# A change to a kernel

A Trainium2 kernel in Tile for eight cores. Each change is traced through the code before it is run; then its result is given, and at the end why.

## The inputs

From the reference program:

~~~python
kernel_name = 'mk_recurrent_d1_jaxref_r4_57ef6a'
~~~

The reference program's inputs, by name, type and shape, before any split over the cores:

~~~text
L0_attn_x: bfloat16 [4, 1024, 256]
L0_attn_Wq: bfloat16 [256, 1024]
L0_attn_bq: bfloat16 [1024]
L0_attn_Wkv: bfloat16 [256, 256]
L0_attn_bkv: bfloat16 [256]
L0_attn_Wo: bfloat16 [1024, 256]
L0_ffn_router_w: bfloat16 [256, 8]
L0_ffn_router_b: bfloat16 [8]
L0_ffn_w1: bfloat16 [8, 256, 1024]
L0_ffn_b1: bfloat16 [8, 1024]
L0_ffn_w2: bfloat16 [8, 1024, 256]
L0_ffn_b2: bfloat16 [8, 256]
~~~

## The kernel

This version passes the check below.

~~~python
import math
import numpy as np
import concourse.bass as bass
import concourse.tile as tile
from concourse import mybir
dt = mybir.dt
AF = mybir.ActivationFunctionType
ALU = mybir.AluOpType
AX = mybir.AxisListType
BF, F16, F32, I32, U32 = dt.bfloat16, dt.float16, dt.float32, dt.int32, dt.uint32
T, D, H, HD, E, FF = 1024, 256, 8, 128, 8, 1024
NB = T // 128
CAP = 512
SCALE = 1.0 / math.sqrt(HD)
NEG = -1.0e30
def input_shard_spec():
    return {"L0_attn_x": (("core_a", "core_b"), None, None)}
def _tables():
    pos = np.arange(T, dtype=np.float32)[:, None]
    inv = np.exp(-math.log(10000.0) * np.arange(0, HD, 2, dtype=np.float32) / HD).astype(np.float32)
    ang = pos * inv[None, :]
    pe = np.zeros((T, HD), np.float32)
    pe[:, 0::2] = np.sin(ang)
    pe[:, 1::2] = np.cos(ang)
    pe_k = np.ascontiguousarray((pe * SCALE).T).astype(np.float16)
    own = pe.reshape(NB, 2, 64, HD)
    pe_q = np.stack([own[:, h].reshape(512, HD).T for h in range(2)]).astype(np.float16)
    r = np.arange(128) % 64
    c = np.arange(128)
    mask = np.stack([np.where(c[None, :] > (64 * h + r)[:, None], NEG, 0.0) for h in range(2)]).astype(np.float32)
    return pe_k, np.ascontiguousarray(pe_q), mask
def kernel(tc, ins, outs):
    nc = tc.nc
    out = outs[0]
    x = ins["L0_attn_x"]
    pid = nc.partition_id()
    half = pid % 2
    pe_k_np, pe_q_np, mask_np = _tables()
    pe_k_d = nc.inline_tensor(pe_k_np, name="pe_k_table")
    pe_q_d = nc.inline_tensor(pe_q_np, name="pe_q_table")
    mask_d = nc.inline_tensor(mask_np, name="mask_table")
    with (
        tc.sbuf_pool(name="const", bufs=1) as cp,
        tc.sbuf_pool(name="work", bufs=2) as wp,
        tc.tile_pool(name="dr", bufs=1, space=bass.MemoryType.DRAM) as dp,
        tc.psum_pool(name="ps_s", bufs=2) as ps_s,
        tc.psum_pool(name="ps_t", bufs=1) as ps_t,
        tc.psum_pool(name="ps_a", bufs=3) as ps_a,
    ):
        xk = cp.tile([128, NB, D], BF, name="xk")
        for g in range(2):
            nc.sync.dma_start(out=xk[:, 4 * g:4 * g + 4, :], in_=x[0, 512 * g:512 * g + 512, :].rearrange("(j p) d -> p j d", p=128))
        xo = cp.tile([128, 4, D], BF, name="xo")
        xv = x[0].rearrange("(t q s c) d -> q s c t d", t=4, q=2, s=2)
        for q in range(2):
            nc.sync.dma_start(out=xo[64 * q:64 * q + 64], in_=xv[q, bass.ds(half, 1)].rearrange("s c t d -> (s c) t d"))
        vec = cp.tile([128, 128], BF, name="vec")
        nc.vector.memset(vec[:], 0.0)
        nc.scalar.dma_start(out=vec[0:8, :], in_=ins["L0_attn_bq"][:].rearrange("(a b) -> a b", b=128))
        nc.scalar.dma_start(out=vec[8:10, :], in_=ins["L0_attn_bkv"][:].rearrange("(a b) -> a b", b=128))
        nc.scalar.dma_start(out=vec[10:74, :], in_=ins["L0_ffn_b1"][:, :].rearrange("e (a b) -> (e a) b", b=128))
        nc.scalar.dma_start(out=vec[74:90, :], in_=ins["L0_ffn_b2"][:, :].rearrange("e (a b) -> (e a) b", b=128))
        wkv = cp.tile([128, 2, 256], BF, name="wkv")
        nc.sync.dma_start(out=wkv[:], in_=ins["L0_attn_Wkv"][:, :].rearrange("(k p) n -> p k n", p=128))
        pek = cp.tile([128, T], F16, name="pek")
        nc.sync.dma_start(out=pek[:], in_=pe_k_d[:, :])
        wq = cp.tile([128, 2, 1024], BF, name="wq")
        nc.sync.dma_start(out=wq[:], in_=ins["L0_attn_Wq"][:, :].rearrange("(k p) n -> p k n", p=128))
        peq = cp.tile([128, 512], F16, name="peq")
        nc.sync.dma_start(out=peq[:], in_=pe_q_d[bass.ds(half, 1)].rearrange("s p n -> (s p) n"))
        maskf = cp.tile([128, 128], F32, name="maskf")
        nc.sync.dma_start(out=maskf[:], in_=mask_d[bass.ds(half, 1)].rearrange("s p n -> (s p) n"))
        rw = cp.tile([128, 2, E], BF, name="rw")
        nc.scalar.dma_start(out=rw[:], in_=ins["L0_ffn_router_w"][:, :].rearrange("(k p) e -> p k e", p=128))
        rb = cp.tile([128, E], BF, name="rb")
        nc.scalar.dma_start(out=rb[:], in_=ins["L0_ffn_router_b"][:].partition_broadcast(128))
        wo = cp.tile([128, H, D], BF, name="wo")
        w1 = cp.tile([128, E, 2, FF], BF, name="w1")
        w2 = cp.tile([128, E, 8, D], BF, name="w2")
        nc.sync.dma_start(out=wo[:], in_=ins["L0_attn_Wo"][:, :].rearrange("(h p) n -> p h n", p=128))
        for e in range(E):
            nc.sync.dma_start(out=w1[:, e], in_=ins["L0_ffn_w1"][e].rearrange("(k p) n -> p k n", p=128))
            nc.sync.dma_start(out=w2[:, e], in_=ins["L0_ffn_w2"][e].rearrange("(c p) n -> p c n", p=128))
        id16 = cp.tile([128, 128], F16, name="id16")
        nc.gpsimd.memset(id16[:], 1.0)
        nc.gpsimd.affine_select(out=id16[:], in_=id16[:], pattern=[[-1, 128]], compare_op=ALU.is_equal, fill=0.0, base=0, channel_multiplier=1)
        idb = cp.tile([128, 128], BF, name="idb")
        nc.gpsimd.tensor_copy(out=idb[:], in_=id16[:])
        maskb = cp.tile([128, 128], BF, name="maskb")
        nc.gpsimd.tensor_copy(out=maskb[:], in_=maskf[:])
        ones = cp.tile([128, 128], BF, name="ones")
        nc.gpsimd.memset(ones[:], 1.0)
        tri = cp.tile([128, 128], BF, name="tri")
        nc.gpsimd.affine_select(out=tri[:], in_=ones[:], pattern=[[1, 128]], compare_op=ALU.is_gt, fill=0.0, base=0, channel_multiplier=-1)
        iot = cp.tile([128, CAP], F16, name="iot")
        nc.gpsimd.iota(iot[:], pattern=[[1, CAP]], base=0, channel_multiplier=0, allow_small_or_imprecise_dtypes=True)
        io8 = cp.tile([128, E], F32, name="io8")
        nc.gpsimd.iota(io8[:], pattern=[[1, E]], base=0, channel_multiplier=0, allow_small_or_imprecise_dtypes=True)
        io512 = cp.tile([128, E], F32, name="io512")
        nc.gpsimd.iota(io512[:], pattern=[[CAP, E]], base=0, channel_multiplier=0, allow_small_or_imprecise_dtypes=True)
        mhalf = cp.tile([128, 12], F32, name="mhalf")
        nc.gpsimd.memset(mhalf[:], -0.5)
        nc.scalar.activation(mhalf[:, 0:1], mhalf[:, 0:1], AF.Exp, scale=0.0)
        nc.gpsimd.memset(mhalf[:, 0:1], -0.5)
        mv = cp.tile([128, 12, 2], F32, name="mv")
        rstd = cp.tile([128, 12], F32, name="rstd")
        xn = cp.tile([128, NB, D], F16, name="xn")
        xno = cp.tile([128, 4, D], BF, name="xno")
        def ln_group(src, dst, base):
            for j in range(4):
                st = wp.tile([128, 6], F32, name="st", bufs=4)
                nc.vector.bn_stats(out=st[:], in_=src[:, j, :])
                nc.vector.bn_aggr(out=mv[:, base + j, :], in_=st[:])
            ve = wp.tile([128, 4], F32, name="ve")
            nc.vector.tensor_scalar(out=ve[:], in0=mv[:, base:base + 4, 1], scalar1=1e-5, scalar2=None, op0=ALU.add)
            nc.gpsimd.tensor_tensor(out=rstd[:, base:base + 4], in0=ve[:], in1=mhalf[:, base:base + 4], op=ALU.pow)
            for j in range(4):
                nc.vector.tensor_scalar(out=dst[:, j, :], in0=src[:, j, :], scalar1=mv[:, base + j, 0:1], scalar2=rstd[:, base + j:base + j + 1], op0=ALU.subtract, op1=ALU.mult)
        vps = ps_t.tile([128, 128], BF, name="vps", tag="pt")
        nc.tensor.transpose(vps[:], vec[:], idb[:])
        vt = cp.tile([128, 128], F32, name="vt")
        nc.vector.tensor_copy(out=vt[:], in_=vps[:])
        bks = cp.tile([128, 1], F32, name="bks")
        nc.vector.tensor_scalar(out=bks[:], in0=vt[:, 8:9], scalar1=SCALE, scalar2=None, op0=ALU.mult)
        pekb = pek
        nc.gpsimd.tensor_scalar(out=pekb[:], in0=pek[:], scalar1=bks[:, 0:1], scalar2=1.0, op0=ALU.add, op1=ALU.mult)
        xnT = cp.tile([128, 2, T], F16, name="xnT")
        kT = cp.tile([128, T], F16, name="kT")
        v = cp.tile([128, NB, HD], BF, name="v")
        for g in range(2):
            ln_group(xk[:, 4 * g:4 * g + 4, :], xn[:, 4 * g:4 * g + 4, :], 4 * g)
            tp = ps_t.tile([128, 2, 512], F16, name="tp", tag="pt")
            for j in range(4):
                for k in range(2):
                    nc.tensor.transpose(tp[:, k, 128 * j:128 * j + 128], xn[:, 4 * g + j, 128 * k:128 * k + 128], id16[:])
            nc.vector.tensor_copy(out=xnT[:, :, 512 * g:512 * g + 512], in_=tp[:])
        for g in range(2):
            kp = ps_a.tile([128, 512], F32, name="kp", tag="acc")
            for k in range(2):
                nc.tensor.matmul(kp[:], lhsT=wkv[:, k, 0:128], rhs=xnT[:, k, 512 * g:512 * g + 512], start=(k == 0), stop=(k == 1))
            nc.vector.scalar_tensor_tensor(out=kT[:, 512 * g:512 * g + 512], in0=kp[:], scalar=SCALE, in1=pekb[:, 512 * g:512 * g + 512], op0=ALU.mult, op1=ALU.add)
        q16 = cp.tile([128, NB, H, 64], F16, name="q16")
        h64 = half * 64
        for hd in range(H):
            qp = ps_a.tile([128, NB, 64], F32, name="qp", tag="acc")
            for k in range(2):
                nc.tensor.matmul(qp[:], lhsT=wq[:, k, 128 * hd:128 * hd + 128], rhs=xnT[:, k, :].rearrange("p (m c) -> p m c", c=128)[:, :, bass.ds(h64, 64)], start=(k == 0), stop=(k == 1))
            nc.vector.scalar_tensor_tensor(out=q16[:, :, hd, :], in0=qp[:], scalar=vt[:, hd:hd + 1], in1=peq[:].rearrange("p (m c) -> p m c", c=64), op0=ALU.add, op1=ALU.add)
        for g in range(2):
            vp = ps_a.tile([128, 4, 128], F32, name="vp", tag="acc")
            for j in range(4):
                for k in range(2):
                    nc.tensor.matmul(vp[:, j, :], lhsT=xnT[:, k, 512 * g + 128 * j:512 * g + 128 * j + 128], rhs=wkv[:, k, 128:256], start=(k == 0), stop=(k == 1))
            nc.scalar.copy(v[:, 4 * g:4 * g + 4, :], vp[:])
        ln_group(xo[:], xno[:], 8)
        op_ = ps_t.tile([128, 2, 512], BF, name="op_", tag="pt")
        for t in range(4):
            for k in range(2):
                nc.tensor.transpose(op_[:, k, 128 * t:128 * t + 128], xo[:, t, 128 * k:128 * k + 128], idb[:])
        xoT = cp.tile([128, 2, 512], BF, name="xoT")
        nc.vector.tensor_copy(out=xoT[:], in_=op_[:])
        rp = ps_a.tile([128, 5, E], F32, name="rp", tag="acc")
        for t in range(4):
            for k in range(2):
                nc.tensor.matmul(rp[:, t, :], lhsT=xoT[:, k, 128 * t:128 * t + 128], rhs=rw[:, k, :], start=(k == 0), stop=(k == 1))
        for k in range(2):
            nc.tensor.matmul(rp[:, 4, :], lhsT=ones[:], rhs=rw[:, k, :], start=(k == 0), stop=(k == 1))
        rs_ = cp.tile([128, 5, E], F32, name="rs_")
        nc.vector.tensor_copy(out=rs_[:], in_=rp[:])
        S4 = [128, 4, E]
        lg = cp.tile(S4, F32, name="lg")
        tmp = cp.tile(S4, F32, name="tmp")
        mean_b = mv[:, 8:12, 0:1].to_broadcast(S4)
        rstd_b = rstd[:, 8:12].unsqueeze(2).to_broadcast(S4)
        cs_b = rs_[:, 4:5, :].to_broadcast(S4)
        V = nc.vector
        V.tensor_tensor(out=tmp[:], in0=cs_b, in1=mean_b, op=ALU.mult)
        V.tensor_tensor(out=lg[:], in0=rs_[:, 0:4, :], in1=tmp[:], op=ALU.subtract)
        V.tensor_tensor(out=lg[:], in0=lg[:], in1=rstd_b, op=ALU.mult)
        V.tensor_tensor(out=lg[:], in0=lg[:], in1=rb[:].unsqueeze(1).to_broadcast(S4), op=ALU.add)
        mx = cp.tile([128, 4, 8], F32, name="mx")
        ix = cp.tile([128, 4, 8], U32, name="ix")
        for t in range(4):
            V.max(out=mx[:, t, :], in_=lg[:, t, :])
            V.max_index(out=ix[:, t, :], in_max=mx[:, t, :], in_values=lg[:, t, :])
        ixf = cp.tile([128, 4, 2], F32, name="ixf")
        V.tensor_copy(out=ixf[:], in_=ix[:, :, 0:2])
        oh = [cp.tile(S4, F32, name=f"oh{i}") for i in range(2)]
        for i in range(2):
            V.tensor_tensor(out=oh[i][:], in0=io8[:].unsqueeze(1).to_broadcast(S4), in1=ixf[:, :, i:i + 1].to_broadcast(S4), op=ALU.is_equal)
        keep = cp.tile(S4, BF, name="keep")
        V.tensor_tensor(out=keep[:], in0=oh[0][:], in1=oh[1][:], op=ALU.add)
        gd = cp.tile([128, 4], F32, name="gd")
        V.tensor_tensor(out=gd[:], in0=mx[:, :, 1], in1=mx[:, :, 0], op=ALU.subtract)
        ge = cp.tile([128, 4], F32, name="ge")
        nc.scalar.activation(ge[:], gd[:], AF.Exp)
        g1 = cp.tile([128, 4], F32, name="g1")
        g2 = cp.tile([128, 4], F32, name="g2")
        V.tensor_scalar(out=g1[:], in0=ge[:], scalar1=1.0, scalar2=None, op0=ALU.add)
        V.reciprocal(out=g1[:], in_=g1[:])
        V.tensor_tensor(out=g2[:], in0=g1[:], in1=ge[:], op=ALU.mult)
        cpz = ps_a.tile([128, 2, 32], F32, name="cpz", tag="acc")
        nc.tensor.matmul(cpz[:, 0, :], lhsT=tri[:], rhs=keep[:].rearrange("p t e -> p (t e)"), start=True, stop=True)
        nc.tensor.matmul(cpz[:, 1, :], lhsT=ones[:], rhs=keep[:].rearrange("p t e -> p (t e)"), start=True, stop=True)
        cnt = cp.tile([128, 2, 4, E], F32, name="cnt")
        V.tensor_copy(out=cnt[:].rearrange("p a t e -> p a (t e)"), in_=cpz[:])
        pre = cp.tile([128, 5, E], F32, name="pre")
        V.memset(pre[:, 0, :], 0.0)
        for t in range(4):
            V.tensor_tensor(out=pre[:, t + 1, :], in0=pre[:, t, :], in1=cnt[:, 1, t, :], op=ALU.add)
        ni = cp.tile([128, E], I32, name="ni")
        V.tensor_scalar(out=ni[:], in0=pre[:, 4, :], scalar1=1.0, scalar2=None, op0=ALU.max)
        pos = cp.tile(S4, F32, name="pos")
        V.tensor_tensor(out=pos[:], in0=cnt[:, 0], in1=pre[:, 0:4, :], op=ALU.add)
        posk = cp.tile(S4, F32, name="posk")
        V.scalar_tensor_tensor(out=posk[:], in0=pos[:], scalar=1.0, in1=keep[:], op0=ALU.add, op1=ALU.mult)
        V.tensor_scalar(out=posk[:], in0=posk[:], scalar1=-1.0, scalar2=None, op0=ALU.add)
        V.tensor_tensor(out=pos[:], in0=pos[:], in1=io512[:].unsqueeze(1).to_broadcast(S4), op=ALU.add)
        sl = []
        for i in range(2):
            V.tensor_tensor(out=oh[i][:], in0=oh[i][:], in1=pos[:], op=ALU.mult)
            sf = cp.tile([128, 4], F32, name=f"sf{i}")
            V.tensor_reduce(out=sf[:], in_=oh[i][:], op=ALU.add, axis=AX.X)
            si = cp.tile([128, 4], U32, name=f"si{i}")
            V.tensor_copy(out=si[:], in_=sf[:])
            sl.append(si)
        engs = {"pe": nc.tensor, "act": nc.scalar, "dve": nc.vector}
        regs = {}
        for nm, eng in engs.items():
            for e in range(E):
                n = eng.value_load(ni[0:1, e:e + 1], min_val=1, max_val=CAP)
                r = eng.shape_register(e)
                eng.move_shape([r], [[(1, n)]])
                regs[nm, e] = r
        def dyn(ap, nm, e):
            return ap.shape_from_register(regs[nm, e])
        ydr = dp.tile([E * CAP, D], BF, name="ydr")
        yT2 = [cp.tile([128, 2, CAP], BF, name=f"yT{i}") for i in range(2)]
        for i in range(2):
            nc.gpsimd.memset(yT2[i][:], 0.0)
        def expert(e):
            dm = wp.tile([128, 4, CAP], BF, name="dm")
            for t in range(4):
                V.tensor_scalar(out=dyn(dm[:, t, :], "dve", e), in0=dyn(iot[:], "dve", e), scalar1=posk[:, t, e:e + 1], scalar2=None, op0=ALU.is_equal)
            xs = wp.tile([128, 2, CAP], BF, name="xs")
            for k in range(2):
                xp = ps_a.tile([128, CAP], F32, name="xp", tag="acc")
                for t in range(4):
                    nc.tensor.matmul(dyn(xp[:], "pe", e), lhsT=xno[:, t, 128 * k:128 * k + 128], rhs=dyn(dm[:, t, :], "pe", e), start=(t == 0), stop=(t == 3))
                V.tensor_copy(out=dyn(xs[:, k, :], "dve", e), in_=dyn(xp[:], "dve", e))
            hh = wp.tile([128, 8, CAP], BF, name="hh")
            for c in range(8):
                hp = ps_a.tile([128, CAP], F32, name="hp", tag="acc")
                for k in range(2):
                    nc.tensor.matmul(dyn(hp[:], "pe", e), lhsT=w1[:, e, k, 128 * c:128 * c + 128], rhs=dyn(xs[:, k, :], "pe", e), start=(k == 0), stop=(k == 1))
                b = vt[:, 10 + 8 * e + c:11 + 8 * e + c]
                if c % 2 == 0:
                    nc.scalar.activation(dyn(hh[:, c, :], "act", e), dyn(hp[:], "act", e), AF.Relu, bias=b)
                else:
                    V.tensor_scalar(out=dyn(hh[:, c, :], "dve", e), in0=dyn(hp[:], "dve", e), scalar1=b, scalar2=0.0, op0=ALU.add, op1=ALU.max)
            yT = yT2[e % 2]
            for k in range(2):
                yp = ps_a.tile([128, CAP], F32, name="yp", tag="acc")
                for c in range(8):
                    nc.tensor.matmul(dyn(yp[:], "pe", e), lhsT=w2[:, e, c, 128 * k:128 * k + 128], rhs=dyn(hh[:, c, :], "pe", e), start=(c == 0), stop=(c == 7))
                nc.scalar.activation(dyn(yT[:, k, :], "act", e), dyn(yp[:], "act", e), AF.Identity, bias=vt[:, 74 + 2 * e + k:75 + 2 * e + k])
            tp = ps_t.tile([128, 4, 256], BF, name="ytp", tag="pt")
            for c in range(4):
                for k in range(2):
                    nc.tensor.transpose(tp[:, c, 128 * k:128 * k + 128], yT[:, k, 128 * c:128 * c + 128], idb[:])
            yr = wp.tile([128, 4, 256], BF, name="yr")
            V.tensor_copy(out=yr[:], in_=tp[:])
            nc.sync.dma_start(out=ydr[e * CAP:(e + 1) * CAP, :].rearrange("(c p) d -> p c d", p=128), in_=yr[:])
        aT = cp.tile([128, 4, H, 128], BF, name="aT")
        s_sb = cp.tile([128, 4, D], BF, name="s_sb")
        def attn_block(m):
            n = 128 * (m + 1)
            pT = wp.tile([128, NB, 512], F16, name="pT")
            for hp in range(4):
                sp = ps_s.tile([128, T], F32, name="sp")
                lhsT = q16[:, m, 2 * hp:2 * hp + 2, :].rearrange("p a c -> p (a c)")
                for c0 in range(0, n, 512):
                    w = min(512, n - c0)
                    last = c0 + w == n
                    nc.tensor.matmul(sp[:, c0:c0 + w], lhsT=lhsT, rhs=kT[:, c0:c0 + w], start=True, stop=not last)
                nc.tensor.matmul(sp[:, n - 128:n], lhsT=idb[:], rhs=maskb[:], start=False, stop=True)
                nm = wp.tile([128, 1], F32, name="nm", bufs=4)
                V.tensor_reduce(out=nm[:], in_=sp[:, 0:n], op=ALU.max, axis=AX.X, negate=True)
                pr = wp.tile([128, T], F16, name="pr", bufs=2)
                sm = wp.tile([128, 1], F32, name="sm", bufs=4)
                nc.scalar.activation(pr[:, 0:n], sp[:, 0:n], AF.Exp, bias=nm[:, 0:1], accum_out=sm[:])
                rc = wp.tile([128, 1], F32, name="rc", bufs=4)
                V.reciprocal(out=rc[:], in_=sm[:])
                pn = wp.tile([128, T], F16, name="pn", bufs=2)
                nc.gpsimd.tensor_scalar(out=pn[:, 0:n], in0=pr[:, 0:n], scalar1=rc[:, 0:1], scalar2=1.0, op0=ALU.mult, op1=ALU.mult)
                tp = ps_t.tile([128, NB, 128], F16, name="ptp", tag="pt")
                for j in range(m + 1):
                    nc.tensor.transpose(tp[:, j, :], pn[:, 128 * j:128 * j + 128], id16[:])
                V.tensor_copy(out=pT[:, 0:m + 1, 128 * hp:128 * hp + 128], in_=tp[:, 0:m + 1, :])
            ap_ = ps_a.tile([128, H, 64], F32, name="ap_", tag="acc")
            for j in range(m + 1):
                nc.tensor.matmul(ap_[:].rearrange("p h c -> p (h c)"), lhsT=v[:, j, :], rhs=pT[:, j, :], start=(j == 0), stop=(j == m))
            t, q = m // 2, m % 2
            nc.scalar.activation(aT[:, t, :, 64 * q:64 * q + 64], ap_[:], AF.Identity, bias=vt[:, 9:10])
        def proj(t):
            wps = ps_a.tile([128, D], F32, name="wps", tag="acc")
            for hd in range(H):
                nc.tensor.matmul(wps[:], lhsT=aT[:, t, hd, :], rhs=wo[:, hd, :], start=(hd == 0), stop=(hd == H - 1))
            nc.scalar.copy(s_sb[:, t, :], wps[:])
        order = [7, 6, 5, 4, 3, 2, 1, 0]
        for i, m in enumerate(order):
            attn_block(m)
            if m % 2 == 0:
                proj(m // 2)
            if i < 4:
                expert(2 * i)
                expert(2 * i + 1)
        fin = cp.tile([128, 4, D], BF, name="fin")
        recv = [cp.tile([128, 8, D], BF, name=f"recv{t}") for t in range(4)]
        ov = out[:, :, :].rearrange("b (t q s c) d -> t q c b s d", t=4, q=2, s=2)
        for t in (3, 2, 1, 0):
            ys = []
            for i in range(2):
                yg = wp.tile([128, D], BF, name=f"yg{i}")
                nc.gpsimd.indirect_dma_start(out=yg[:], out_offset=None, in_=ydr[:, :], in_offset=bass.IndirectOffsetOnAxis(ap=sl[i][:, t:t + 1], axis=0))
                ys.append(yg)
            o = wp.tile([128, D], F32, name="o")
            V.tensor_scalar(out=o[:], in0=ys[0][:], scalar1=g1[:, t:t + 1], scalar2=None, op0=ALU.mult)
            V.scalar_tensor_tensor(out=o[:], in0=ys[1][:], scalar=g2[:, t:t + 1], in1=o[:], op0=ALU.mult, op1=ALU.add)
            th = wp.tile([128, D], F32, name="th")
            nc.scalar.activation(th[:], o[:], AF.Tanh, scale=0.5)
            V.scalar_tensor_tensor(out=o[:], in0=th[:], scalar=1.0, in1=o[:], op0=ALU.add, op1=ALU.mult)
            V.scalar_tensor_tensor(out=o[:], in0=o[:], scalar=0.5, in1=s_sb[:, t, :], op0=ALU.mult, op1=ALU.mult)
            V.tensor_tensor(out=fin[:, t, :], in0=o[:], in1=xo[:, t, :], op=ALU.add)
            with tc.collective(replica_groups=[list(range(8))], shared_outs=[recv[t][:]], sems=1) as cc:
                (sem,) = cc.sems
                inc = cc.remote_dma_broadcast_einops(recv[t][:], fin[:, t, :], remote_sem=sem, repeat="R p f -> S p R f")
                cc.wait_inc(sem, inc, acquire=[recv[t][:]])
            for q in range(2):
                for b in range(4):
                    nc.sync.dma_start(out=ov[t, q, :, b], in_=recv[t][64 * q:64 * q + 64, 2 * b:2 * b + 2, :])
~~~

## The check

Each version is built for the chip and then run in the instruction-level simulator with its race detector on. The run must end, and the outputs must be finite and agree with the reference within bounds. A version can fail by a data race, a semaphore race, a deadlock, NaN or inf, wrong values, a read of memory that it has not written, or a refusal by the build. The simulator fills memory that was never written with NaN and refuses most reads of bytes that still belong to an earlier tile. Tile gives a tile its slot at its first write; tiles of one tag take their slots in the order in which the code first writes them, while other ready work may be reordered; a deadlock over slots is found when the kernel is built. The race detector takes semaphore waits and drains, with what follows from them, as order. Queue order serves between TensorE's matmuls and transposes, except in the row-tile case below; on another engine it does not order a compute instruction's write after an earlier compute instruction's read, whatever the distance. It also counts as data races, when nothing orders them, two engines on one PSUM bank and 32-partition quadrant, reads included; two matmuls from different row tiles of one tiling mode into one bank and quadrant; and two Pool instructions in which different Q7 cores both read or both write the same 16 partitions, the cores being counted from each operand's start partition. A wait on an engine's compute instruction covers its earlier compute instructions. Most reads of SBUF or PSUM bytes last written under another tensor's name are refused, padding included.

## Change 1, to the kernel above

~~~diff
--- before.py
+++ after.py
@@ -1,4 +1,5 @@
 import math
+import ml_dtypes
 import numpy as np
 import concourse.bass as bass
 import concourse.tile as tile
@@ -22,13 +23,17 @@
     pe = np.zeros((T, HD), np.float32)
     pe[:, 0::2] = np.sin(ang)
     pe[:, 1::2] = np.cos(ang)
-    pe_k = np.ascontiguousarray((pe * SCALE).T).astype(np.float16)
-    own = pe.reshape(NB, 2, 64, HD)
-    pe_q = np.stack([own[:, h].reshape(512, HD).T for h in range(2)]).astype(np.float16)
-    r = np.arange(128) % 64
-    c = np.arange(128)
-    mask = np.stack([np.where(c[None, :] > (64 * h + r)[:, None], NEG, 0.0) for h in range(2)]).astype(np.float32)
-    return pe_k, np.ascontiguousarray(pe_q), mask
+    blk = pe.reshape(NB, 64, 2, HD).transpose(0, 2, 1, 3)
+    pe_k = np.ascontiguousarray(blk.reshape(T, HD).T).astype(np.float16)
+    pe_q = np.stack([np.ascontiguousarray(blk[:, h].reshape(512, HD).T) for h in range(2)]).astype(np.float16)
+    r = np.arange(64)
+    ktok = (2 * r[None, :] + np.arange(2)[:, None]).reshape(128)
+    mask = np.zeros((2, 128, 192), np.float32)
+    for h in range(2):
+        m = np.where(ktok[None, :] > (2 * r + h)[:, None], NEG, 0.0)
+        mask[h, :, 0:128] = np.concatenate([m, m])
+        mask[h, :, 128:192] = m.T
+    return pe_k, pe_q, mask.astype(ml_dtypes.bfloat16)
 def kernel(tc, ins, outs):
     nc = tc.nc
     out = outs[0]
@@ -44,32 +49,36 @@
         tc.sbuf_pool(name="work", bufs=2) as wp,
         tc.tile_pool(name="dr", bufs=1, space=bass.MemoryType.DRAM) as dp,
         tc.psum_pool(name="ps_s", bufs=2) as ps_s,
+        tc.psum_pool(name="ps_v", bufs=3) as ps_v,
         tc.psum_pool(name="ps_t", bufs=1) as ps_t,
-        tc.psum_pool(name="ps_a", bufs=3) as ps_a,
     ):
+        V = nc.vector
         xk = cp.tile([128, NB, D], BF, name="xk")
+        xv = x[0].rearrange("(g j r s) d -> g s r j d", g=2, r=64, s=2)
         for g in range(2):
-            nc.sync.dma_start(out=xk[:, 4 * g:4 * g + 4, :], in_=x[0, 512 * g:512 * g + 512, :].rearrange("(j p) d -> p j d", p=128))
-        xo = cp.tile([128, 4, D], BF, name="xo")
-        xv = x[0].rearrange("(t q s c) d -> q s c t d", t=4, q=2, s=2)
-        for q in range(2):
-            nc.sync.dma_start(out=xo[64 * q:64 * q + 64], in_=xv[q, bass.ds(half, 1)].rearrange("s c t d -> (s c) t d"))
+            for s in range(2):
+                eng = nc.sync if s == 0 else nc.scalar
+                eng.dma_start(out=xk[64 * s:64 * s + 64, 4 * g:4 * g + 4, :], in_=xv[g, s])
         vec = cp.tile([128, 128], BF, name="vec")
-        nc.vector.memset(vec[:], 0.0)
+        V.memset(vec[:], 0.0)
+        wkv = cp.tile([128, 2, 256], BF, name="wkv")
+        nc.sync.dma_start(out=wkv[:], in_=ins["L0_attn_Wkv"][:, :].rearrange("(k p) n -> p k n", p=128))
         nc.scalar.dma_start(out=vec[0:8, :], in_=ins["L0_attn_bq"][:].rearrange("(a b) -> a b", b=128))
         nc.scalar.dma_start(out=vec[8:10, :], in_=ins["L0_attn_bkv"][:].rearrange("(a b) -> a b", b=128))
         nc.scalar.dma_start(out=vec[10:74, :], in_=ins["L0_ffn_b1"][:, :].rearrange("e (a b) -> (e a) b", b=128))
         nc.scalar.dma_start(out=vec[74:90, :], in_=ins["L0_ffn_b2"][:, :].rearrange("e (a b) -> (e a) b", b=128))
-        wkv = cp.tile([128, 2, 256], BF, name="wkv")
-        nc.sync.dma_start(out=wkv[:], in_=ins["L0_attn_Wkv"][:, :].rearrange("(k p) n -> p k n", p=128))
+        wq = cp.tile([128, 2, 1024], BF, name="wq")
+        nc.sync.dma_start(out=wq[:], in_=ins["L0_attn_Wq"][:, :].rearrange("(k p) n -> p k n", p=128))
         pek = cp.tile([128, T], F16, name="pek")
         nc.sync.dma_start(out=pek[:], in_=pe_k_d[:, :])
-        wq = cp.tile([128, 2, 1024], BF, name="wq")
-        nc.sync.dma_start(out=wq[:], in_=ins["L0_attn_Wq"][:, :].rearrange("(k p) n -> p k n", p=128))
         peq = cp.tile([128, 512], F16, name="peq")
         nc.sync.dma_start(out=peq[:], in_=pe_q_d[bass.ds(half, 1)].rearrange("s p n -> (s p) n"))
-        maskf = cp.tile([128, 128], F32, name="maskf")
-        nc.sync.dma_start(out=maskf[:], in_=mask_d[bass.ds(half, 1)].rearrange("s p n -> (s p) n"))
+        maskb = cp.tile([128, 192], BF, name="maskb")
+        nc.sync.dma_start(out=maskb[:], in_=mask_d[bass.ds(half, 1)].rearrange("s p n -> (s p) n"))
+        bvb = cp.tile([128, HD], BF, name="bvb")
+        nc.scalar.dma_start(out=bvb[:], in_=ins["L0_attn_bkv"][HD:2 * HD].partition_broadcast(128))
+        xo = cp.tile([128, 4, D], BF, name="xo")
+        nc.sync.dma_start(out=xo[:], in_=x[0].rearrange("(t p s) d -> s p t d", p=128, s=2)[bass.ds(half, 1)].rearrange("s p t d -> (s p) t d"))
         rw = cp.tile([128, 2, E], BF, name="rw")
         nc.scalar.dma_start(out=rw[:], in_=ins["L0_ffn_router_w"][:, :].rearrange("(k p) e -> p k e", p=128))
         rb = cp.tile([128, E], BF, name="rb")
@@ -77,19 +86,167 @@
         wo = cp.tile([128, H, D], BF, name="wo")
         w1 = cp.tile([128, E, 2, FF], BF, name="w1")
         w2 = cp.tile([128, E, 8, D], BF, name="w2")
-        nc.sync.dma_start(out=wo[:], in_=ins["L0_attn_Wo"][:, :].rearrange("(h p) n -> p h n", p=128))
         for e in range(E):
             nc.sync.dma_start(out=w1[:, e], in_=ins["L0_ffn_w1"][e].rearrange("(k p) n -> p k n", p=128))
             nc.sync.dma_start(out=w2[:, e], in_=ins["L0_ffn_w2"][e].rearrange("(c p) n -> p c n", p=128))
+        nc.sync.dma_start(out=wo[:], in_=ins["L0_attn_Wo"][:, :].rearrange("(h p) n -> p h n", p=128))
+        warm = cp.tile([128, 128], BF, name="warm")
+        V.memset(warm[:], 0.0)
+        wps0 = ps_t.tile([128, 128], F32, name="wps0", tag="pt")
+        for i in range(48):
+            nc.tensor.matmul(wps0[:], lhsT=warm[:], rhs=warm[:], start=True, stop=True)
+        mhalf = cp.tile([128, 12], F32, name="mhalf")
+        nc.gpsimd.memset(mhalf[:], -0.5)
+        wact = cp.tile([128, 1], F32, name="wact")
+        nc.scalar.activation(wact[:], mhalf[:, 0:1], AF.Exp, scale=0.0)
         id16 = cp.tile([128, 128], F16, name="id16")
         nc.gpsimd.memset(id16[:], 1.0)
         nc.gpsimd.affine_select(out=id16[:], in_=id16[:], pattern=[[-1, 128]], compare_op=ALU.is_equal, fill=0.0, base=0, channel_multiplier=1)
         idb = cp.tile([128, 128], BF, name="idb")
         nc.gpsimd.tensor_copy(out=idb[:], in_=id16[:])
-        maskb = cp.tile([128, 128], BF, name="maskb")
-        nc.gpsimd.tensor_copy(out=maskb[:], in_=maskf[:])
+        mv = cp.tile([128, 12, 2], F32, name="mv")
+        rstd = cp.tile([128, 12], F32, name="rstd")
+        xn = cp.tile([128, NB, D], F16, name="xn")
+        xno = cp.tile([128, 4, D], BF, name="xno")
+        def ln_stats(src, base):
+            for j in range(4):
+                st = wp.tile([128, 6], F32, name="st", bufs=4)
+                V.bn_stats(out=st[:], in_=src[:, j, :])
+                V.bn_aggr(out=mv[:, base + j, :], in_=st[:])
+            ve = wp.tile([128, 4], F32, name="ve")
+            V.tensor_scalar(out=ve[:], in0=mv[:, base:base + 4, 1], scalar1=1e-5, scalar2=None, op0=ALU.add)
+            nc.gpsimd.tensor_tensor(out=rstd[:, base:base + 4], in0=ve[:], in1=mhalf[:, base:base + 4], op=ALU.pow)
+        def ln_apply(src, dst, base):
+            for j in range(4):
+                V.tensor_scalar(out=dst[:, j, :], in0=src[:, j, :], scalar1=mv[:, base + j, 0:1], scalar2=rstd[:, base + j:base + j + 1], op0=ALU.subtract, op1=ALU.mult)
+        for g in range(2):
+            ln_stats(xk[:, 4 * g:4 * g + 4, :], 4 * g)
+        xnT = cp.tile([128, 2, T], F16, name="xnT")
+        kT = cp.tile([128, T], F16, name="kT")
+        v = cp.tile([128, NB, HD + 1], BF, name="v")
+        nc.gpsimd.memset(v[:, :, HD:HD + 1], 1.0)
+        vps = ps_v.tile([128, 128], BF, name="vps", tag="pv")
+        nc.tensor.transpose(vps[:], vec[:], idb[:])
+        vt = cp.tile([128, 128], F32, name="vt")
+        for g in range(2):
+            ln_apply(xk[:, 4 * g:4 * g + 4, :], xn[:, 4 * g:4 * g + 4, :], 4 * g)
+            tp = ps_v.tile([128, 2, 512], F16, name="tp", tag="pv")
+            for j in range(4):
+                for k in range(2):
+                    nc.tensor.transpose(tp[:, k, 128 * j:128 * j + 128], xn[:, 4 * g + j, 128 * k:128 * k + 128], id16[:])
+            if g == 0:
+                V.tensor_copy(out=vt[:], in_=vps[:])
+            for k in range(2):
+                eng = V.tensor_copy if k == 0 else nc.scalar.copy
+                eng(xnT[:, k, 512 * g:512 * g + 512], tp[:, k, :])
         ones = cp.tile([128, 128], BF, name="ones")
         nc.gpsimd.memset(ones[:], 1.0)
+        maskT = cp.tile([128, H, 64], BF, name="maskT")
+        nc.gpsimd.tensor_copy(out=maskT[:], in_=maskb[:, 128:192].unsqueeze(1).to_broadcast([128, H, 64]))
+        q16 = cp.tile([128, NB, H, 64], F16, name="q16")
+        h64 = half * 64
+        def kproj(g):
+            kp = ps_v.tile([128, 512], F32, name="kp", tag="pv")
+            for k in range(2):
+                nc.tensor.matmul(kp[:], lhsT=wkv[:, k, 0:128], rhs=xnT[:, k, 512 * g:512 * g + 512], start=(k == 0), stop=(k == 1))
+            V.scalar_tensor_tensor(out=kT[:, 512 * g:512 * g + 512], in0=kp[:], scalar=vt[:, 8:9], in1=pek[:, 512 * g:512 * g + 512], op0=ALU.add, op1=ALU.add)
+        def qproj(g):
+            for h2 in range(4):
+                qp = ps_s.tile([128, 2, 512], F32, name="qp", tag="sp")
+                for a in range(2):
+                    hd = 2 * h2 + a
+                    qv = qp[:, a, 0:256].rearrange("p (m c) -> p m c", c=64)
+                    for k in range(2):
+                        nc.tensor.matmul(qv, lhsT=wq[:, k, 128 * hd:128 * hd + 128], rhs=xnT[:, k, 512 * g:512 * g + 512].rearrange("p (m c) -> p m c", c=128)[:, :, bass.ds(h64, 64)], start=(k == 0), stop=(k == 1))
+                    V.scalar_tensor_tensor(out=q16[:, 4 * g:4 * g + 4, hd, :], in0=qv, scalar=vt[:, hd:hd + 1], in1=peq[:, 256 * g:256 * g + 256].rearrange("p (m c) -> p m c", c=64), op0=ALU.add, op1=ALU.add)
+        def vproj(g):
+            vp = ps_v.tile([128, 4, 128], F32, name="vp", tag="pv")
+            for j in range(4):
+                for k in range(2):
+                    nc.tensor.matmul(vp[:, j, :], lhsT=xnT[:, k, 512 * g + 128 * j:512 * g + 128 * j + 128], rhs=wkv[:, k, 128:256], start=(k == 0), stop=(k == 1))
+            V.tensor_tensor(out=v[:, 4 * g:4 * g + 4, 0:HD], in0=vp[:], in1=bvb[:].unsqueeze(1).to_broadcast([128, 4, HD]), op=ALU.add)
+        kproj(0)
+        qproj(1)
+        kproj(1)
+        aT = cp.tile([128, 4, H, 128], BF, name="aT")
+        s_sb = cp.tile([128, 4, D], BF, name="s_sb")
+        rcall = cp.tile([128, 7, 4], F32, name="rcall")
+        negc = cp.tile([128, 1], F32, name="negc")
+        steps = []
+        for m in range(NB - 1, 0, -1):
+            js = list(range(m + 1))
+            for i in range(0, m + 1, 2):
+                steps.append((m, js[i:i + 2]))
+        sidx = {m: [i for i, st_ in enumerate(steps) if st_[0] == m] for m in range(1, NB)}
+        pts, pvs = {}, {}
+        def scores(i):
+            m, js = steps[i]
+            sp = ps_s.tile([128, 2, 512], F32, name="sp")
+            qv = q16[:, m, :, :].rearrange("p a c -> p (a c)")
+            for a, j in enumerate(js):
+                nc.tensor.matmul(sp[:, a, :], lhsT=kT[:, 128 * j:128 * j + 128], rhs=qv, start=True, stop=(j != m))
+                if j == m:
+                    nc.tensor.matmul(sp[:, a, :], lhsT=idb[:], rhs=maskT[:].rearrange("p a c -> p (a c)"), start=False, stop=True)
+            if i == 0:
+                cm = cp.tile([128, 1], BF, name="cm")
+                V.tensor_reduce(out=cm[:], in_=sp[:, 0, :], op=ALU.max, axis=AX.X)
+                cps = ps_t.tile([128, 1], F32, name="cps", tag="pt")
+                nc.tensor.matmul(cps[:], lhsT=ones[:], rhs=cm[:], start=True, stop=True)
+                V.tensor_scalar(out=negc[:], in0=cps[:], scalar1=-1.06 * SCALE / 128.0, scalar2=None, op0=ALU.mult)
+            pt = wp.tile([128, 2, 512], BF, name="pt", bufs=8)
+            n = len(js)
+            nc.scalar.activation(pt[:, 0:n, :], sp[:, 0:n, :], AF.Exp, bias=negc[:, 0:1], scale=SCALE)
+            pts[i] = pt
+        def values(m, u):
+            p = u // 2
+            if u % 2 == 0:
+                pvs[m, p] = ps_v.tile([128, 2, HD + 1], F32, name=f"pv{p}", tag="pv")
+            pv = pvs[m, p]
+            for j in range(m + 1):
+                pt = pts[sidx[m][0] + j // 2]
+                nc.tensor.matmul(pv[:, u % 2, :], lhsT=pt[:, j % 2, 128 * u:128 * u + 128], rhs=v[:, j, :], start=(j == 0), stop=(j == m))
+            if u % 2 == 1:
+                rc = rcall[:, m - 1, 2 * p:2 * p + 2]
+                V.reciprocal(out=rc, in_=pv[:, :, HD])
+                an = wp.tile([128, 2, HD], BF, name=f"an{p}", bufs=2)
+                V.tensor_tensor(out=an[:], in0=pv[:, :, 0:HD], in1=rc.unsqueeze(2).to_broadcast([128, 2, HD]), op=ALU.mult)
+                ans.setdefault(m, []).append(an)
+        ans = {}
+        def flush(m):
+            tp = ps_t.tile([128, 4, 128], BF, name="atp", tag="pt")
+            for u in range(4):
+                nc.tensor.transpose(tp[:, u, :], ans[m][u // 2][:, u % 2, :], idb[:])
+            t, q = m // 2, m % 2
+            V.tensor_copy(out=aT[:, t, :, 64 * q:64 * q + 64], in_=tp[:].rearrange("p u (h c) -> p (u h) c", h=2))
+        def attn_exact(m):
+            n = 128 * (m + 1)
+            pT = wp.tile([128, NB, 512], F16, name="pT", bufs=1)
+            for hp in range(4):
+                sp = ps_s.tile([128, T], F32, name="spx", tag="sp")
+                lhsT = q16[:, m, 2 * hp:2 * hp + 2, :].rearrange("p a c -> p (a c)")
+                for c0 in range(0, n, 512):
+                    w = min(512, n - c0)
+                    nc.tensor.matmul(sp[:, c0:c0 + w], lhsT=lhsT, rhs=kT[:, c0:c0 + w], start=True, stop=(c0 + w != n))
+                nc.tensor.matmul(sp[:, n - 128:n], lhsT=idb[:], rhs=maskb[:, 0:128], start=False, stop=True)
+                nm = wp.tile([128, 1], F32, name="nm", bufs=4)
+                V.tensor_reduce(out=nm[:], in_=sp[:, 0:n], op=ALU.max, axis=AX.X, negate=True)
+                V.tensor_scalar(out=nm[:], in0=nm[:], scalar1=SCALE, scalar2=None, op0=ALU.mult)
+                pr = wp.tile([128, T], F16, name="pr", bufs=1)
+                sm = wp.tile([128, 1], F32, name="sm", bufs=4)
+                nc.scalar.activation(pr[:, 0:n], sp[:, 0:n], AF.Exp, bias=nm[:, 0:1], scale=SCALE, accum_out=sm[:])
+                rc = wp.tile([128, 1], F32, name="rc", bufs=4)
+                V.reciprocal(out=rc[:], in_=sm[:])
+                pn = wp.tile([128, T], F16, name="pn", bufs=1)
+                V.tensor_scalar(out=pn[:, 0:n], in0=pr[:, 0:n], scalar1=rc[:, 0:1], scalar2=None, op0=ALU.mult)
+                tp = ps_t.tile([128, NB, 128], F16, name="ptp", tag="pt")
+                for j in range(m + 1):
+                    nc.tensor.transpose(tp[:, j, :], pn[:, 128 * j:128 * j + 128], id16[:])
+                V.tensor_copy(out=pT[:, 0:m + 1, 128 * hp:128 * hp + 128], in_=tp[:, 0:m + 1, :])
+            ap_ = ps_v.tile([128, H, 64], F32, name="ap_", tag="pv")
+            for j in range(m + 1):
+                nc.tensor.matmul(ap_[:].rearrange("p h c -> p (h c)"), lhsT=v[:, j, 0:HD], rhs=pT[:, j, :], start=(j == 0), stop=(j == m))
+            t, q = m // 2, m % 2
+            nc.scalar.copy(aT[:, t, :, 64 * q:64 * q + 64], ap_[:])
         tri = cp.tile([128, 128], BF, name="tri")
         nc.gpsimd.affine_select(out=tri[:], in_=ones[:], pattern=[[1, 128]], compare_op=ALU.is_gt, fill=0.0, base=0, channel_multiplier=-1)
         iot = cp.tile([128, CAP], F16, name="iot")
@@ -98,68 +255,15 @@
         nc.gpsimd.iota(io8[:], pattern=[[1, E]], base=0, channel_multiplier=0, allow_small_or_imprecise_dtypes=True)
         io512 = cp.tile([128, E], F32, name="io512")
         nc.gpsimd.iota(io512[:], pattern=[[CAP, E]], base=0, channel_multiplier=0, allow_small_or_imprecise_dtypes=True)
-        mhalf = cp.tile([128, 12], F32, name="mhalf")
-        nc.gpsimd.memset(mhalf[:], -0.5)
-        nc.scalar.activation(mhalf[:, 0:1], mhalf[:, 0:1], AF.Exp, scale=0.0)
-        nc.gpsimd.memset(mhalf[:, 0:1], -0.5)
-        mv = cp.tile([128, 12, 2], F32, name="mv")
-        rstd = cp.tile([128, 12], F32, name="rstd")
-        xn = cp.tile([128, NB, D], F16, name="xn")
-        xno = cp.tile([128, 4, D], BF, name="xno")
-        def ln_group(src, dst, base):
-            for j in range(4):
-                st = wp.tile([128, 6], F32, name="st", bufs=4)
-                nc.vector.bn_stats(out=st[:], in_=src[:, j, :])
-                nc.vector.bn_aggr(out=mv[:, base + j, :], in_=st[:])
-            ve = wp.tile([128, 4], F32, name="ve")
-            nc.vector.tensor_scalar(out=ve[:], in0=mv[:, base:base + 4, 1], scalar1=1e-5, scalar2=None, op0=ALU.add)
-            nc.gpsimd.tensor_tensor(out=rstd[:, base:base + 4], in0=ve[:], in1=mhalf[:, base:base + 4], op=ALU.pow)
-            for j in range(4):
-                nc.vector.tensor_scalar(out=dst[:, j, :], in0=src[:, j, :], scalar1=mv[:, base + j, 0:1], scalar2=rstd[:, base + j:base + j + 1], op0=ALU.subtract, op1=ALU.mult)
-        vps = ps_t.tile([128, 128], BF, name="vps", tag="pt")
-        nc.tensor.transpose(vps[:], vec[:], idb[:])
-        vt = cp.tile([128, 128], F32, name="vt")
-        nc.vector.tensor_copy(out=vt[:], in_=vps[:])
-        bks = cp.tile([128, 1], F32, name="bks")
-        nc.vector.tensor_scalar(out=bks[:], in0=vt[:, 8:9], scalar1=SCALE, scalar2=None, op0=ALU.mult)
-        pekb = pek
-        nc.gpsimd.tensor_scalar(out=pekb[:], in0=pek[:], scalar1=bks[:, 0:1], scalar2=1.0, op0=ALU.add, op1=ALU.mult)
-        xnT = cp.tile([128, 2, T], F16, name="xnT")
-        kT = cp.tile([128, T], F16, name="kT")
-        v = cp.tile([128, NB, HD], BF, name="v")
-        for g in range(2):
-            ln_group(xk[:, 4 * g:4 * g + 4, :], xn[:, 4 * g:4 * g + 4, :], 4 * g)
-            tp = ps_t.tile([128, 2, 512], F16, name="tp", tag="pt")
-            for j in range(4):
-                for k in range(2):
-                    nc.tensor.transpose(tp[:, k, 128 * j:128 * j + 128], xn[:, 4 * g + j, 128 * k:128 * k + 128], id16[:])
-            nc.vector.tensor_copy(out=xnT[:, :, 512 * g:512 * g + 512], in_=tp[:])
-        for g in range(2):
-            kp = ps_a.tile([128, 512], F32, name="kp", tag="acc")
-            for k in range(2):
-                nc.tensor.matmul(kp[:], lhsT=wkv[:, k, 0:128], rhs=xnT[:, k, 512 * g:512 * g + 512], start=(k == 0), stop=(k == 1))
-            nc.vector.scalar_tensor_tensor(out=kT[:, 512 * g:512 * g + 512], in0=kp[:], scalar=SCALE, in1=pekb[:, 512 * g:512 * g + 512], op0=ALU.mult, op1=ALU.add)
-        q16 = cp.tile([128, NB, H, 64], F16, name="q16")
-        h64 = half * 64
-        for hd in range(H):
-            qp = ps_a.tile([128, NB, 64], F32, name="qp", tag="acc")
-            for k in range(2):
-                nc.tensor.matmul(qp[:], lhsT=wq[:, k, 128 * hd:128 * hd + 128], rhs=xnT[:, k, :].rearrange("p (m c) -> p m c", c=128)[:, :, bass.ds(h64, 64)], start=(k == 0), stop=(k == 1))
-            nc.vector.scalar_tensor_tensor(out=q16[:, :, hd, :], in0=qp[:], scalar=vt[:, hd:hd + 1], in1=peq[:].rearrange("p (m c) -> p m c", c=64), op0=ALU.add, op1=ALU.add)
-        for g in range(2):
-            vp = ps_a.tile([128, 4, 128], F32, name="vp", tag="acc")
-            for j in range(4):
-                for k in range(2):
-                    nc.tensor.matmul(vp[:, j, :], lhsT=xnT[:, k, 512 * g + 128 * j:512 * g + 128 * j + 128], rhs=wkv[:, k, 128:256], start=(k == 0), stop=(k == 1))
-            nc.scalar.copy(v[:, 4 * g:4 * g + 4, :], vp[:])
-        ln_group(xo[:], xno[:], 8)
-        op_ = ps_t.tile([128, 2, 512], BF, name="op_", tag="pt")
+        ln_stats(xo[:], 8)
+        ln_apply(xo[:], xno[:], 8)
+        op_ = ps_v.tile([128, 2, 512], BF, name="op_", tag="pv")
         for t in range(4):
             for k in range(2):
                 nc.tensor.transpose(op_[:, k, 128 * t:128 * t + 128], xo[:, t, 128 * k:128 * k + 128], idb[:])
         xoT = cp.tile([128, 2, 512], BF, name="xoT")
         nc.vector.tensor_copy(out=xoT[:], in_=op_[:])
-        rp = ps_a.tile([128, 5, E], F32, name="rp", tag="acc")
+        rp = ps_v.tile([128, 5, E], F32, name="rp", tag="pv")
         for t in range(4):
             for k in range(2):
                 nc.tensor.matmul(rp[:, t, :], lhsT=xoT[:, k, 128 * t:128 * t + 128], rhs=rw[:, k, :], start=(k == 0), stop=(k == 1))
@@ -173,7 +277,6 @@
         mean_b = mv[:, 8:12, 0:1].to_broadcast(S4)
         rstd_b = rstd[:, 8:12].unsqueeze(2).to_broadcast(S4)
         cs_b = rs_[:, 4:5, :].to_broadcast(S4)
-        V = nc.vector
         V.tensor_tensor(out=tmp[:], in0=cs_b, in1=mean_b, op=ALU.mult)
         V.tensor_tensor(out=lg[:], in0=rs_[:, 0:4, :], in1=tmp[:], op=ALU.subtract)
         V.tensor_tensor(out=lg[:], in0=lg[:], in1=rstd_b, op=ALU.mult)
@@ -199,7 +302,7 @@
         V.tensor_scalar(out=g1[:], in0=ge[:], scalar1=1.0, scalar2=None, op0=ALU.add)
         V.reciprocal(out=g1[:], in_=g1[:])
         V.tensor_tensor(out=g2[:], in0=g1[:], in1=ge[:], op=ALU.mult)
-        cpz = ps_a.tile([128, 2, 32], F32, name="cpz", tag="acc")
+        cpz = ps_v.tile([128, 2, 32], F32, name="cpz", tag="pv")
         nc.tensor.matmul(cpz[:, 0, :], lhsT=tri[:], rhs=keep[:].rearrange("p t e -> p (t e)"), start=True, stop=True)
         nc.tensor.matmul(cpz[:, 1, :], lhsT=ones[:], rhs=keep[:].rearrange("p t e -> p (t e)"), start=True, stop=True)
         cnt = cp.tile([128, 2, 4, E], F32, name="cnt")
@@ -244,23 +347,25 @@
                 V.tensor_scalar(out=dyn(dm[:, t, :], "dve", e), in0=dyn(iot[:], "dve", e), scalar1=posk[:, t, e:e + 1], scalar2=None, op0=ALU.is_equal)
             xs = wp.tile([128, 2, CAP], BF, name="xs")
             for k in range(2):
-                xp = ps_a.tile([128, CAP], F32, name="xp", tag="acc")
+                xp = ps_v.tile([128, CAP], F32, name="xp", tag="pv")
                 for t in range(4):
                     nc.tensor.matmul(dyn(xp[:], "pe", e), lhsT=xno[:, t, 128 * k:128 * k + 128], rhs=dyn(dm[:, t, :], "pe", e), start=(t == 0), stop=(t == 3))
                 V.tensor_copy(out=dyn(xs[:, k, :], "dve", e), in_=dyn(xp[:], "dve", e))
             hh = wp.tile([128, 8, CAP], BF, name="hh")
-            for c in range(8):
-                hp = ps_a.tile([128, CAP], F32, name="hp", tag="acc")
-                for k in range(2):
-                    nc.tensor.matmul(dyn(hp[:], "pe", e), lhsT=w1[:, e, k, 128 * c:128 * c + 128], rhs=dyn(xs[:, k, :], "pe", e), start=(k == 0), stop=(k == 1))
-                b = vt[:, 10 + 8 * e + c:11 + 8 * e + c]
-                if c % 2 == 0:
-                    nc.scalar.activation(dyn(hh[:, c, :], "act", e), dyn(hp[:], "act", e), AF.Relu, bias=b)
-                else:
-                    V.tensor_scalar(out=dyn(hh[:, c, :], "dve", e), in0=dyn(hp[:], "dve", e), scalar1=b, scalar2=0.0, op0=ALU.add, op1=ALU.max)
+            for c2 in range(4):
+                hp = ps_s.tile([128, 2, CAP], F32, name="hp", tag="sp")
+                for a in range(2):
+                    c = 2 * c2 + a
+                    for k in range(2):
+                        nc.tensor.matmul(dyn(hp[:, a, :], "pe", e), lhsT=w1[:, e, k, 128 * c:128 * c + 128], rhs=dyn(xs[:, k, :], "pe", e), start=(k == 0), stop=(k == 1))
+                    b = vt[:, 10 + 8 * e + c:11 + 8 * e + c]
+                    if a == 0:
+                        nc.scalar.activation(dyn(hh[:, c, :], "act", e), dyn(hp[:, a, :], "act", e), AF.Relu, bias=b)
+                    else:
+                        V.tensor_scalar(out=dyn(hh[:, c, :], "dve", e), in0=dyn(hp[:, a, :], "dve", e), scalar1=b, scalar2=0.0, op0=ALU.add, op1=ALU.max)
             yT = yT2[e % 2]
             for k in range(2):
-                yp = ps_a.tile([128, CAP], F32, name="yp", tag="acc")
+                yp = ps_v.tile([128, CAP], F32, name="yp", tag="pv")
                 for c in range(8):
                     nc.tensor.matmul(dyn(yp[:], "pe", e), lhsT=w2[:, e, c, 128 * k:128 * k + 128], rhs=dyn(hh[:, c, :], "pe", e), start=(c == 0), stop=(c == 7))
                 nc.scalar.activation(dyn(yT[:, k, :], "act", e), dyn(yp[:], "act", e), AF.Identity, bias=vt[:, 74 + 2 * e + k:75 + 2 * e + k])
@@ -271,53 +376,54 @@
             yr = wp.tile([128, 4, 256], BF, name="yr")
             V.tensor_copy(out=yr[:], in_=tp[:])
             nc.sync.dma_start(out=ydr[e * CAP:(e + 1) * CAP, :].rearrange("(c p) d -> p c d", p=128), in_=yr[:])
-        aT = cp.tile([128, 4, H, 128], BF, name="aT")
-        s_sb = cp.tile([128, 4, D], BF, name="s_sb")
-        def attn_block(m):
-            n = 128 * (m + 1)
-            pT = wp.tile([128, NB, 512], F16, name="pT")
-            for hp in range(4):
-                sp = ps_s.tile([128, T], F32, name="sp")
-                lhsT = q16[:, m, 2 * hp:2 * hp + 2, :].rearrange("p a c -> p (a c)")
-                for c0 in range(0, n, 512):
-                    w = min(512, n - c0)
-                    last = c0 + w == n
-                    nc.tensor.matmul(sp[:, c0:c0 + w], lhsT=lhsT, rhs=kT[:, c0:c0 + w], start=True, stop=not last)
-                nc.tensor.matmul(sp[:, n - 128:n], lhsT=idb[:], rhs=maskb[:], start=False, stop=True)
-                nm = wp.tile([128, 1], F32, name="nm", bufs=4)
-                V.tensor_reduce(out=nm[:], in_=sp[:, 0:n], op=ALU.max, axis=AX.X, negate=True)
-                pr = wp.tile([128, T], F16, name="pr", bufs=2)
-                sm = wp.tile([128, 1], F32, name="sm", bufs=4)
-                nc.scalar.activation(pr[:, 0:n], sp[:, 0:n], AF.Exp, bias=nm[:, 0:1], accum_out=sm[:])
-                rc = wp.tile([128, 1], F32, name="rc", bufs=4)
-                V.reciprocal(out=rc[:], in_=sm[:])
-                pn = wp.tile([128, T], F16, name="pn", bufs=2)
-                nc.gpsimd.tensor_scalar(out=pn[:, 0:n], in0=pr[:, 0:n], scalar1=rc[:, 0:1], scalar2=1.0, op0=ALU.mult, op1=ALU.mult)
-                tp = ps_t.tile([128, NB, 128], F16, name="ptp", tag="pt")
-                for j in range(m + 1):
-                    nc.tensor.transpose(tp[:, j, :], pn[:, 128 * j:128 * j + 128], id16[:])
-                V.tensor_copy(out=pT[:, 0:m + 1, 128 * hp:128 * hp + 128], in_=tp[:, 0:m + 1, :])
-            ap_ = ps_a.tile([128, H, 64], F32, name="ap_", tag="acc")
-            for j in range(m + 1):
-                nc.tensor.matmul(ap_[:].rearrange("p h c -> p (h c)"), lhsT=v[:, j, :], rhs=pT[:, j, :], start=(j == 0), stop=(j == m))
-            t, q = m // 2, m % 2
-            nc.scalar.activation(aT[:, t, :, 64 * q:64 * q + 64], ap_[:], AF.Identity, bias=vt[:, 9:10])
+        for i in sidx[7]:
+            scores(i)
+            if i == 1:
+                vproj(0)
+            if i == 2:
+                qproj(0)
+                vproj(1)
+        for m in range(NB - 1, 0, -1):
+            nxt = list(sidx[m - 1]) if m > 1 else []
+            for u in range(4):
+                if nxt and (u == 0 or len(nxt) >= 4 - u):
+                    scores(nxt.pop(0))
+                values(m, u)
+                if u == 1 and m + 1 in ans:
+                    flush(m + 1)
+            for i in nxt:
+                scores(i)
+        flush(1)
+        attn_exact(0)
+        rr = cp.tile([128, 2], F32, name="rr")
+        rcv = rcall[:].rearrange("p m u -> p (m u)")
+        V.tensor_reduce(out=rr[:, 0:1], in_=rcv, op=ALU.min, axis=AX.X)
+        V.tensor_reduce(out=rr[:, 1:2], in_=rcv, op=ALU.max, axis=AX.X)
+        okt = cp.tile([128, 2], F32, name="okt")
+        V.tensor_scalar(out=okt[:, 0:1], in0=rr[:, 0:1], scalar1=1e-35, scalar2=None, op0=ALU.is_ge)
+        V.tensor_scalar(out=okt[:, 1:2], in0=rr[:, 1:2], scalar1=1e25, scalar2=None, op0=ALU.is_le)
+        okb = cp.tile([128, 1], BF, name="okb")
+        V.tensor_tensor(out=okb[:], in0=okt[:, 0:1], in1=okt[:, 1:2], op=ALU.mult)
+        okp = ps_t.tile([128, 1], F32, name="okp", tag="pt")
+        nc.tensor.matmul(okp[:], lhsT=ones[:], rhs=okb[:], start=True, stop=True)
+        bad = cp.tile([128, 1], I32, name="bad")
+        V.tensor_scalar(out=bad[:], in0=okp[:], scalar1=127.5, scalar2=None, op0=ALU.is_lt)
         def proj(t):
-            wps = ps_a.tile([128, D], F32, name="wps", tag="acc")
+            wps = ps_v.tile([128, D], F32, name="wps", tag="pv")
             for hd in range(H):
                 nc.tensor.matmul(wps[:], lhsT=aT[:, t, hd, :], rhs=wo[:, hd, :], start=(hd == 0), stop=(hd == H - 1))
             nc.scalar.copy(s_sb[:, t, :], wps[:])
-        order = [7, 6, 5, 4, 3, 2, 1, 0]
-        for i, m in enumerate(order):
-            attn_block(m)
-            if m % 2 == 0:
-                proj(m // 2)
-            if i < 4:
-                expert(2 * i)
-                expert(2 * i + 1)
+        for e in range(E):
+            expert(e)
+        flag = nc.values_load(bad[0:1, 0:1], min_val=0, max_val=1)
+        with tc.If(flag > 0):
+            for m in range(NB - 1, 0, -1):
+                attn_exact(m)
+        for t in (3, 2, 1, 0):
+            proj(t)
         fin = cp.tile([128, 4, D], BF, name="fin")
         recv = [cp.tile([128, 8, D], BF, name=f"recv{t}") for t in range(4)]
-        ov = out[:, :, :].rearrange("b (t q s c) d -> t q c b s d", t=4, q=2, s=2)
+        ov = out[:, :, :].rearrange("b (t p s) d -> t p b (s d)", t=4, s=2)
         for t in (3, 2, 1, 0):
             ys = []
             for i in range(2):
@@ -336,6 +442,4 @@
                 (sem,) = cc.sems
                 inc = cc.remote_dma_broadcast_einops(recv[t][:], fin[:, t, :], remote_sem=sem, repeat="R p f -> S p R f")
                 cc.wait_inc(sem, inc, acquire=[recv[t][:]])
-            for q in range(2):
-                for b in range(4):
-                    nc.sync.dma_start(out=ov[t, q, :, b], in_=recv[t][64 * q:64 * q + 64, 2 * b:2 * b + 2, :])
+            nc.sync.dma_start(out=ov[t], in_=recv[t][:].rearrange("p (b s) d -> p b (s d)", s=2))
~~~

### Trace

1. The hunks in order.
 - `_tables`: keys of a block are reordered as (s, r), token 2r+s; the mask becomes bf16 [2,128,192]; pe_k is no longer scaled.
 - Pools: `ps_a` (3) goes and `ps_v` (3, tag `pv`) comes; `ps_s` and `ps_t` stay.
 - Loads: `xk`, `xo`, `maskb` [128,192] and `bvb` change; `wo` moves last.
 - Warm-up matmuls into `wps0`; `wact`; layer norm is split into stats and apply.
 - K, Q and V projections are functions; `v` gains a ones column.
 - New transposed attention: `scores`, `values`, `flush`, with `pt` (bufs=8), `an0`/`an1`, `rcall`, `negc`, `cm`. `attn_exact` is kept as a fallback with `pT`, `pr`, `pn` at bufs=1.
 - Router and expert PSUM tiles move to `pv` and `sp`.
 - Range check, `tc.If(flag > 0)`, then `proj`; one output DMA per t.

2. PSUM. `ps_s`: `[128,2,512]` fp32 is 4096 B, two banks, times 2 = 4. `ps_v`: at most 2048 B, times 3 = 3. `ps_t`: 1. The total is 8 banks, exactly the 8 available. `pv` is 2·129·4 = 1032 B, within one bank.

3. Token order. `(g j r s)` puts token 2r+s of block 4g+j on partition 64s+r, as `blk` does. Queries take columns `bass.ds(h64, 64)`, token 2r+half. `aT` column 64q+c of t is token 256t+128q+2c+half = 256t+2(64q+c)+half, the same as `xo` partition p=64q+c. On output, `recv` slot 2b+s goes to `(s d)` of batch b. These agree.

4. Mask and scale. `m.T` is [128 keys, 64 queries], broadcast over 8 heads; `idb` as lhsT adds it to the [key, (h c)] scores. K is unscaled and `scale=SCALE` sits in the exponent, so −1e30 gives 0. V's bias is added once, in `vproj`, and dividing by column HD leaves it intact; `attn_exact` drops its own bias.

5. Accumulation in `pv`. Does the second half's `start=True` spoil the first? For u=0 all m+1 matmuls precede u=1's first. By the Trainium skill's page on PSUM, `first_mm` clears bits and not data, so the finished half survives.

6. `pt` slots. m=7 makes 4 steps and m=6 makes 4 more during `values(7, u)`: 8 live. m=5's first `pt` takes slot 0, whose readers, `values(7, ·)`, were all issued earlier. m=1 has one step. For m=6 the last step has n=1, and only `pt[:, 0]` is read for j=6. No slot cycle appears. `an0` of m+1 is flushed at u=1 of m, before `an0` of m−1 is needed; two slots serve.

7. Two engines on one bank: `tp` [128,2,512] fp16 is 2048 B, one bank, read by `V.tensor_copy` for k=0 and `nc.scalar.copy` for k=1. Tile serializes same-bank pairs of two engines within one tensor, which orders them. In `hp` each `a` has its own bank. On `sp` of step 0, the exponent waits for `negc`, which follows the DVE reduce.

8. Reads before writes: `ones` and `maskT` are written before `scores(0)`; q16 blocks 4–7 come from `qproj(1)`; `qproj(0)` is issued at i=2, before m=3. `rcall` is filled for all seven m before `rr`. `aT` block 0 comes from `attn_exact(0)`.

9. SBUF space. The old kernel is already close, so bytes are needed (per partition, small tiles rounded to 32). Const pool:
 - xk 4096, vec 256, wkv 1024, wq 4096, pek 2048, peq 1024, maskb 384, bvb 256, xo 2048, rw and rb 64: 15296.
 - wo 4096, w1 32768, w2 32768: 69632, running 84928.
 - warm 256, mhalf and wact 96, id16 and idb 512, mv and rstd 160, xn 4096, xno 2048: 7168, running 92096.
 - xnT 4096, kT 2048, v 2080, vt 512, ones 256, maskT 1024, q16 8192: 18208, running 110304.
 - aT 8192, s_sb 2048, rcall, negc and cm 192, tri 256, iot 1024, io8 and io512 64, xoT 2048: 13824, running 124128.
 - router small tiles about 1984; yT 4096, fin 2048, recv 4·4096 = 16384, check tiles 128: 24640, running 148768.

10. Work pool: dm 2·4096 = 8192, xs 4096, hh 16384, yr 4096, yg0/yg1 2048, o 2048, th 2048: 38912. Attention: pT 8192, pr 2048, pn 2048, pt 8·2048 = 16384, an0/an1 2048: 30720. Small tiles (st, ve, nm, sm, rc) are 576. The sum is 70208, and the whole is 218976 B = 213.8 KiB.

11. The limit. The Trainium skill's SBUF page gives 224 KiB active less 16 KiB of descriptor scratch, about 208 KiB = 212992 B. Is the sum consistent with the passing kernel? There the attention tiles are pT 16384, pr 4096, pn 4096 = 24576, so work is 64064. Const there lacks bvb, warm, wact, maskT, the wider v and maskb, rcall, negc, cm and the check tiles, but has maskf and bks: about 147264. The total is 211328 B, under the limit by 1664. The change adds about 6.1 KB in work and 1.5 KB in const, so it ends about 5984 B over. The bufs=1 cuts free 12288 B, while `pt` and `an` add 18432 B. Each tag holds its own slots, and nothing printed lets `pt` share with `pT` or `dm`.

12. Remaining places. The `xo` view merges a size-1 `s` of stride 256 with `p` of stride 512; the builder's handling of that merge is not printed. The `cm` reduce is a maximum, not a sum. `nc.values_load` and its code are not shown either.

13. Weighing. Order, slots, masks and PSUM close. The space total does not: 213.8 KiB against about 208 KiB, certain on every schedule and met at the build. The doubt is the exact usable size. The forecast is a refusal by the build for lack of SBUF space.

Verdict before the run: the build refuses it (chance of passing: 35 in 100).

### Result

The version was refused by the build.

~~~text
ValueError: Not enough space for pool "work" with 68.5625 kb per partition, max_allocated=0 in MemoryType.SB. There was 62.5625 kb per partition left
Pool allocated at kernel.py:58
~~~

## Trying a fix

Steps 10 and 11 found it: pool "work" needs 68.5625 kb, their 70208 B, against 62.5625 kb left, so 6144 B must go. `pT` and `hh` are both 8192 B and used in turn; sharing tag `hh` frees 8192 B and keeps `pt` at eight slots.

~~~diff
--- before.py
+++ after.py
@@ -221,5 +221,5 @@
         def attn_exact(m):
             n = 128 * (m + 1)
-            pT = wp.tile([128, NB, 512], F16, name="pT", bufs=1)
+            pT = wp.tile([128, NB, 512], F16, name="pT", tag="hh")
             for hp in range(4):
                 sp = ps_s.tile([128, T], F32, name="spx", tag="sp")
~~~

The pool falls to 62016 B against 64064 B left. The `pT` of block 0 is read out before expert 1 needs its slot, and the fallback's `pT` tiles follow expert 7, so no slot cycle arises. Every part of a shared slot is written before it is read. The remaining risk is a fault that the space refusal hid, in the runtime `tc.If`, a race or the values. Chance of passing: 79 in 100.

The patched version passed the check.

The pools now fit and the whole check passes; nothing was run on a chip. The patch cures the fault for the check. It keeps `pt` at `bufs=8` and the fallback. Given up are `pT`'s own slot and the freedom of `pT` and `hh` to be live without waiting for each other's slots. The projection inputs in `const`, dead after the projections, are another place.

## Why change 1 failed

The rule is arithmetic: each tag placed without `offset=` holds its own slots, each as large as the tag's largest tile, and the pools open at the same time must together fit one partition. The tile sizes come from the code and the room left from the message; the Trainium skill's SBUF page gives about 208 KiB usable. Before the change no eight-slot `pt` stood beside the other tiles, and the kernel had 1504 B free; `const` then grew by as much.

On a chip. The build refuses this version, so no program exists and nothing reaches a chip.

The trace in hindsight. The forecast was right. Steps 9 to 11 decided it: the sum for `work` equals the message's figure to the byte, and the recounted `const` sum stands at 148768 B.

Step 11 is false in two values, both reckoned from a ceiling of 212992 B: "under the limit by 1664", where the message's figures give 1504, and "it ends about 5984 B over", where the message gives 6144. With those sums the ceiling was 212832 B, 160 B below the 212992 B taken from the page's approximate 208 KiB; the printed code does not show where the 160 B go.

The result settles step 13's doubt over the usable size. Step 12's unprinted parts, the `xo` view merge and `nc.values_load`, stand unchanged in the patched version, which passed, so neither was a fault there.

To carry over. When a change adds a tag with many slots, such as `pt` at `bufs=8`, while the old path stays as a fallback, add every tag's padded bytes times its slots in both SBUF pools and compare with about 208 KiB per partition.
